# A change to a kernel

A Trainium2 kernel in raw Bass. Each change is traced through the code before it is run; then its result is given, and at the end why.

## The inputs

The reference program's inputs, by name, type and shape:

~~~text
x: float32 [4, 256, 256]
ctx_512: float32 [4, 256, 64]
g_xattn: float32 [1]
g_ffn: float32 [1]
L0_xattn_W0: float32 [8, 64, 32]
L0_xattn_a_self0: float32 [8, 32]
L0_xattn_a_neigh0: float32 [8, 32]
L0_xattn_b0: float32 [8, 32]
L0_xattn_W1: float32 [8, 256, 32]
L0_xattn_a_self1: float32 [8, 32]
L0_xattn_a_neigh1: float32 [8, 32]
L0_xattn_b1: float32 [8, 32]
L0_ffn_w_router: float32 [8, 256]
L0_ffn_wg: float32 [8, 640, 256]
L0_ffn_wu: float32 [8, 640, 256]
L0_ffn_wd: float32 [8, 256, 640]
L0_ffn_sg: float32 [2, 640, 256]
L0_ffn_su: float32 [2, 640, 256]
L0_ffn_sd: float32 [2, 256, 640]
~~~

## The kernel

This version passes the check below. Parts that the changes do not touch are left out, as marked.

~~~python
# ... lines 1 to 3 stand in the diff
F32 = mybir.dt.float32
BF16 = mybir.dt.bfloat16
U32 = mybir.dt.uint32
I32 = mybir.dt.int32
ALU = mybir.AluOpType
ACT = mybir.ActivationFunctionType
AX = mybir.AxisListType
P = 128
B, N, D = 4, 256, 256
F_IN = 64
HEADS, FO = 8, 32
E, NSH, I = 8, 2, 640
T = B * N
HV = N // P
TT = T // P
KC = D // P
IC = I // P
TOPK = 2
SLOT_TILES = TOPK * TT + E - 1
REGION = T + P
REGIONS = E + 1
ROW = D + 8
W_COL, ID_COL = D, D + 1
QUAD = 4
UNITS = HV * HEADS // QUAD
# ... lines 29 to 33 left out
GU = 2 * I
W_EXP = KC * GU + IC * D
GATE_CHUNKS = ((0, 256), (256, 256), (512, 128))
# ... lines 37 to 43 stand in the diff
PEELED = 4
ROUTED_LOOPS = (SLOT_TILES - 1 - PEELED) // SLOTS_IN
N_PARAMS = 2 * LAYERS * D + 2
QUADS = HEADS // QUAD
ORDER = ((0, 0), (1, 0), (2, 0), (0, 1), (3, 0), (1, 1), (2, 1), (3, 1))
STREAM = len(ORDER)
ALL_UNITS = STREAM * UNITS
LAST = STREAM - 1
PAIR = 2
# ... lines 53 to 67 left out
def filler_slots(w):
    if w < FIRST_FILL:
        return ()
    if w < SECOND_FILL:
        first = 2 * (w - FIRST_FILL) - 1
        return tuple((0, s) if 0 <= s < PIECES + len(DOWNS) else None for s in (first, first + 1))
# ... lines 74 to 79 stand in the diff
def build(nc, x, ctx_t, w0, w1, params, bias_t, w_router, w_experts, slots, out):
    with ExitStack() as stack:
        def sb(name, shape, dt=F32):
            return stack.enter_context(nc.sbuf_tensor(name, shape, dt))[(slice(None),) * len(shape)]
        def bank(name, shape, dt=F32):
            return stack.enter_context(nc.psum_tensor(name, shape, dt))[(slice(None),) * len(shape)]
# ... lines 86 to 92 stand in the diff
        router_w = sb("router_w", [P, KC, E])
        tanh_gates = sb("tanh_gates", [P, 2])
        hidden = sb("hidden", [P, NSH * IC * N])
        hid_shared = hidden.rearrange("p (e i n) -> p e i n", e=NSH, i=IC)
        hid = hidden[:, 0:2 * I].rearrange("p (s i) -> p s i", s=2)
        hid_t = hidden[:, 2 * I:4 * I].rearrange("p (s i n) -> p s i n", s=2, i=IC)
        gate_tanh = sb("gate_tanh", [P, 3, N])
        gate_silu = sb("gate_silu", [P, 3, N])
        y_sb = sb("y_sb", [P, HV, D])
        tile_in = sb("tile_in", [P, SLOTS_IN, ROW])
        tile_t = sb("tile_t", [P, 2, KC, P])
        w1_sb = sb("w1_sb", [P, KC, D])
# ... lines 105 to 107 left out
        def carve(shape, dt=F32):
            n = 1
            for s in shape[1:]:
                n *= s
            n = n if dt == F32 else (n + 1) // 2
            a = scratch_at[0]
            scratch_at[0] = a + n
            assert scratch_at[0] <= E * W_EXP
            v = weights[:, a:a + n]
            if dt != F32:
                v = v.bitcast(dt)
            if len(shape) == 3:
                v = v.rearrange("p (a b) -> p a b", a=shape[1])
            return v
        x_in = [carve([P, HV, D]) if n < PAIR else sb(f"x_in{n}", [P, HV, D]) for n in range(B)]
# ... lines 123 to 131 left out
        feat = [carve([P, HV, D]) for c in range(PAIR)]
        parts_t = [carve([P, N], BF16) for c in range(PAIR)]
        rest = carve([P, N])
        logits = carve([P, AHEAD, QUAD * N])
        probs_t = carve([P, 2, QUAD * HV * P])
        neg_max = carve([P, AHEAD, QUAD])
        sums = carve([P, PAIR, HV * HEADS])
        o_inv = carve([P, HV * HEADS])
        invb = carve([P, QUADS, N])
        bias = carve([P, 3, LAYERS * QUADS])
        stats = [carve([P, HV, 8]) for c in range(PAIR)]
        att = carve([P, QUADS, N])
        inv_wide = att.rearrange("p a (h f) -> p (a h) f", f=FO)
# ... lines 145 to 150 stand in the diff
        def bias_col(kind, layer, quad):
            a = layer * QUADS + quad
            return bias[:, kind, a:a + 1]
        ps_z = bank("ps_z", [P, 2, 512])
        ps_pt = bank("ps_pt", [P, QUAD * HV * P])
        ps_y = ps_pt.rearrange("p (h c d) -> p h c d", h=HV, c=PAIR)
        ps_f = bank("ps_f", [P, 512])
        ps_t = bank("ps_t", [P, 512])
        ps_o = bank("ps_o", [P, 512])
        ps_gu = bank("ps_gu", [P, 512])
        ps_chunk = (ps_gu, ps_z[:, 0, :], ps_z[:, 1, :])
        ld_w0, ld_w1, ld_router = sem("ld_w0"), sem("ld_w1"), sem("ld_router")
        ld_params0, ld_params = sem("ld_params0"), sem("ld_params")
        ld_x = [sem(f"ld_x{n}") for n in range(B)]
        ld_ctx = [sem(f"ld_ctx{c}") for c in range(PAIR)]
        ld_shared = sem("ld_shared")
        ld_expert = [sem(f"ld_expert{e}") for e in range(E)]
        const_step, ident_ready = sem("const_step"), sem("ident_ready")
        pick8_ready, pick_ready, ramp_ready = sem("pick8_ready"), sem("pick_ready"), sem("ramp_ready")
        gates_ready, prod_ready, wa_step, wa_ready = sem("gates_ready"), sem("prod_ready"), sem("wa_step"), sem("wa_ready")
        dstep, bn_ready, var_ready, inv_ready, mask_ready = sem("dstep"), sem("bn_ready"), sem("var_ready"), sem("inv_ready"), sem("mask_ready")
        mask_step = sem("mask_step")
        pool_passed = sem("pool_passed")
        node_scores, feat_ready, feat_copied, parts_ready = sem("node_scores"), sem("feat_ready"), sem("feat_copied"), sem("parts_ready")
        z_ready, z_copied, bent_ready, max_ready = sem("z_ready"), sem("z_copied"), sem("bent_ready"), sem("max_ready")
        probs_ready, probs_turned = sem("probs_ready"), sem("probs_turned")
        probs_copied = sem("probs_copied")
        o_ready, o_read, exp_ready = sem("o_ready"), sem("o_read"), sem("exp_ready")
        sums_inverted, invb_turned, invb_copied = sem("sums_inverted"), sem("invb_turned"), sem("invb_copied")
        h0_ready, h1_ready, h1_turned, h1_read = sem("h0_ready"), sem("h1_ready"), sem("h1_turned"), sem("h1_read")
        ld_bias, bias_ready = sem("ld_bias"), sem("bias_ready")
        x_norm_ready, x_norm_turned, x_norm_copied = sem("x_norm_ready"), sem("x_norm_turned"), sem("x_norm_copied")
        rows_copied, router_ready, router_exped = sem("rows_copied"), sem("router_ready"), sem("router_exped")
        both_ready, ranks_ready, ranks_read = sem("both_ready"), sem("ranks_ready"), sem("ranks_read")
        sent_ready, st_rows = sem("sent_ready"), sem("st_rows")
        gu_ready, tanh_ready, silu_ready, hid_ready = sem("gu_ready"), sem("tanh_ready"), sem("silu_ready"), sem("hid_ready")
        y_ready, y_saved, st_base = sem("y_ready"), sem("y_saved"), sem("st_base")
        fill_step, st_fill, table_ready = sem("fill_step"), sem("st_fill"), sem("table_ready")
        r_gu, r_tanh, r_silu, r_hid = sem("r_gu"), sem("r_tanh"), sem("r_silu"), sem("r_hid")
        r_ht, r_htc, r_y, r_ysb = sem("r_ht"), sem("r_htc"), sem("r_y"), sem("r_ysb")
        r_ld = [sem(f"r_ld{i}") for i in range(SLOTS_IN)]
        r_xt, r_xtc, r_add = sem("r_xt"), sem("r_xtc"), sem("r_add")
        w_exp = weights.rearrange("p (e w) -> p e w", e=E + NSH)
        router_exp = sb("router_exp", [P, HV, E])
        score_r = sb("score_r", [P, HV, E])
        sel = sb("sel", [P, TOPK, HV * E])
        both_bf = sb("both_bf", [P, HV * E], BF16)
        tmp_r = sb("tmp_r", [P, HV * E])
        best = sb("best", [P, TOPK, HV])
        top_r = sb("top_r", [P, HV])
# ... lines 201 to 207 stand in the diff
        cmp_r = sb("cmp_r", [P, SLOT_TILES * E])
        start_r = sb("start_r", [P, SLOT_TILES])
        expert_f = sb("expert_f", [P, SLOT_TILES])
        expert_i = sb("expert_i", [P, SLOT_TILES], I32)
        row_i = sb("row_i", [P, SLOT_TILES], I32)
        ramp_pri = sb("ramp_pri", [P, E])
        ramp_region = sb("ramp_region", [P, E])
        ramp_128 = sb("ramp_128", [P, TT])
        ramp_tile = sb("ramp_tile", [P, SLOT_TILES])
# ... lines 217 to 224 left out
        def _(sp):
            def load_ctx(n):
                sp.dma_start(ctx_sb[n % PAIR][0:F_IN, :], ctx_t[n]).then_inc(ld_ctx[n % PAIR], 16)
            def load_x(n):
                sp.dma_start(x_in[n], x[n * N:(n + 1) * N, :].rearrange("(h p) d -> p h d", p=P)).then_inc(ld_x[n], 16)
# ... lines 230 to 237 left out
            sp.dma_start(w1_sb, w1.rearrange("(k p) n -> p k n", p=P)).then_inc(ld_w1, 16)
            sp.dma_start(bias[:, 0, :], bias_t).then_inc(ld_bias, 16)
            sp.dma_start(router_w, w_router.rearrange("(k p) e -> p k e", p=P)).then_inc(ld_router, 16)
            for n in range(PAIR, B):
                load_x(n)
            for n in range(PAIR, B):
                sp.wait_ge(feat_ready, n - PAIR + 1)
                load_ctx(n)
            sp.dma_start(w_exp[:, E:E + NSH, :], w_experts[E:E + NSH].rearrange("e p w -> p e w")).then_inc(ld_shared, 16)
            sp.wait_ge(fill_step, 3)
            fill = pad_row.rearrange("p (o r) -> p o r", o=1).to_broadcast([P, REGION // P, ROW])
            for e in range(REGIONS):
                sp.dma_start(slots[e * REGION:(e + 1) * REGION, :].rearrange("(k p) r -> p k r", p=P), fill).then_inc(st_fill, 16)
            sp.dma_start(out[T:T + P, :], zero_row).then_inc(st_fill, 16)
            for e in range(E - LATE):
# ... lines 253 to 258 stand in the diff
            sp.wait_ge(table_ready, 1)
            def load_tile(j, slot):
                row = sp.value_load(row_i[0:1, bass.ds(j, 1)], min_val=0, max_val=REGION * REGIONS - P)
                sp.dma_start(tile_in[:, slot, :], slots[bass.ds(row, P), :]).then_inc(r_ld[slot], 16)
            for j in range(SLOTS_IN):
                load_tile(j, j)
            FULL = SLOT_TILES // SLOTS_IN - 1
            with sp.Fori(1, 1 + FULL) as q:
                for s in range(SLOTS_IN):
                    j = SLOTS_IN * q + s
                    sp.wait_ge(r_add, 16 * (j - SLOTS_IN + 1))
                    load_tile(j, s)
            for j in range(SLOTS_IN * (1 + FULL), SLOT_TILES):
                sp.wait_ge(r_add, 16 * (j - SLOTS_IN + 1))
                load_tile(j, j % SLOTS_IN)
            sp.wait_ge(r_add, 16 * SLOT_TILES)
        @block.gpsimd
        def _(pool):
# ... lines 277 to 291 left out
            pool.memset(ones_bf, 1.0).then_inc(ramp_ready, 1)
            pool.memset(below, 1.0).then_inc(const_step, 1)
            pool.wait_ge(const_step, 5)
            pool.affine_select(out=below, in_=below, compare_op=ALU.is_gt, fill=0.0, base=0,
                               pattern=[[1, P]], channel_multiplier=-1).then_inc(ramp_ready, 1)
            for ramp, step, first, mult in ((ramp_pri, -1, E, 0), (ramp_128, P, 0, 0), (ramp_tile, 1, 0, 0),
                                            (ramp_region, REGION, 0, 0), (next_row, REGION, 0, 0), (token_id, P, 0, 1)):
                pool.iota(ramp, pattern=[[step, ramp.shape[1]]], base=first, channel_multiplier=mult,
                          allow_small_or_imprecise_dtypes=True).then_inc(ramp_ready, 1)
            pool.memset(zero_row, 0.0).then_inc(fill_step, 1)
            pool.memset(pad_row, 0.0).then_inc(fill_step, 1)
# ... lines 303 to 327 stand in the diff
                    pool.tensor_scalar(mask[n][:, half, :], x_in[n][:, half, :], stats[c][:, half, 6:7], stats[c][:, half, 7:8],
                                       ALU.subtract, ALU.mult).then_inc(mask_step, 1)
                pool.wait_ge(mask_step, HV * (n + 1))
                pool.tensor_scalar(mask[n], mask[n], 1.0, MASK, ALU.subtract, ALU.mult).then_inc(mask_ready, 1)
            for n in range(B):
# ... lines 333 to 338 left out
                        pool.tensor_tensor(wa_prod[1 + k].rearrange("p a (h f) -> p a h f", f=FO),
                                           w1_sb[:, k, :].rearrange("p (s h f) -> p s h f", s=1, h=HEADS).to_broadcast([P, SIDES, HEADS, FO]),
                                           a_of[:, 1], ALU.mult).then_inc(prod_ready, 1)
# ... lines 342 to 354 stand in the diff
                pool.sem_inc(pool_passed, 1)
                pool.indirect_dma_start(
                    out=out, out_offset=bass.IndirectOffsetOnAxis(ap=tile_in[:, slot, ID_COL:ID_COL + 1].bitcast(U32), axis=0),
                    in_=y_sb[:, y_slot, :], in_offset=None, compute_op=ALU.add).then_inc(r_add, 16)
                pool.wait_ge(r_add, 16 * (j + 1))
            with pool.Fori(0, SLOT_TILES // SLOTS_IN) as q:
                for s in range(SLOTS_IN):
                    add_tile(SLOTS_IN * q + s, s, s % 2)
            for j in range(SLOT_TILES - SLOT_TILES % SLOTS_IN, SLOT_TILES):
                add_tile(j, j % SLOTS_IN, j % 2)
        @block.tensor
        def _(pe):
# ... lines 367 to 402 left out
            def scores(w):
                L, u = w // UNITS, w % UNITS
                half, quad = u // 2, u % 2
                v = parts_t[L % PAIR]
                if u == 0:
                    pe.wait_ge(parts_ready, L + 1)
                if w > 0:
                    pe.wait_ge(z_copied, w)
                for pair in range(QUAD // 2):
                    h = quad * QUAD + 2 * pair
                    pe.matmul(ps_z[:, pair, :], v[0:PART_ROWS, half * P:(half + 1) * P],
                              pick_self[0:PART_ROWS, h:h + 2, :], start=True, stop=False, skip_group_check=True)
                    for i in range(2):
                        mm = pe.matmul(ps_z[:, pair, i * N:(i + 1) * N], pick_neigh[0:PART_ROWS, h + i, :],
                                       v[0:PART_ROWS, :], start=False, stop=True, skip_group_check=True)
                mm.then_inc(z_ready, 1)
# ... lines 419 to 425 left out
            def weigh(w):
                L, u = w // UNITS, w % UNITS
                half, quad = u // 2, u % 2
# ... lines 429 to 442 left out
            def turn_rows(src, done):
                for half in range(HV):
                    for k in range(KC):
                        mm = pe.transpose(ps_t[:, (k * HV + half) * P:(k * HV + half + 1) * P],
                                          src[:, half, k * P:(k + 1) * P], ident)
                mm.then_inc(done, 1)
            def spread_inverse(L):
# ... lines 450 to 453 left out
                for quad in range(QUADS):
                    for half in range(HV):
                        a = half * HEADS + quad * QUAD
                        v = inv_wide[:, a:a + QUAD, :].rearrange("p h f -> p (h f)")
                        mm = pe.transpose(ps_f[:, quad * N + half * P:quad * N + (half + 1) * P], v, ident)
                mm.then_inc(invb_turned, 1)
            def turn_h1(L):
                n = ORDER[L][0]
                pe.wait_ge(h1_ready, n + 1)
                for half in range(HV):
                    for quad in range(QUADS):
                        mm = pe.transpose(ps_t[:, half * D + quad * P:half * D + (quad + 1) * P],
                                          elu[L % PAIR][:, quad, half * P:(half + 1) * P], ident)
# ... lines 467 to 473 stand in the diff
                    for k in range(KC):
                        mm = pe.matmul(dst[:, half * E:(half + 1) * E], x_norm_t[n % PAIR][:, k, half * P:(half + 1) * P],
                                       router_w[:, k, :], start=(k == 0), stop=(k == KC - 1))
                mm.then_inc(router_ready, 1)
            def ranks(n, dst):
                pe.wait_ge(both_ready, n + 1)
                first, second = both_bf[:, 0:E], both_bf[:, E:2 * E]
                pe.matmul(dst[:, 0:E], below, first, start=True, stop=True)
                pe.matmul(dst[:, E:2 * E], below, second, start=True, stop=False)
                pe.matmul(dst[:, E:2 * E], ones_bf, first, start=False, stop=True)
                pe.matmul(dst[:, 2 * E:3 * E], ones_bf, first, start=True, stop=False)
                pe.matmul(dst[:, 2 * E:3 * E], ones_bf, second, start=False, stop=True).then_inc(ranks_ready, 1)
            def gate_up(n, i, dst):
                base = (E + i // IC) * W_EXP
                for part, col in enumerate(gate_col(i % IC)):
                    for k in range(KC):
                        a = base + k * GU + col
                        mm = pe.matmul(dst[:, part * N:(part + 1) * N], weights[:, a:a + P],
                                       x_norm_t[n % PAIR][:, k, :], start=(k == 0), stop=(k == KC - 1))
                mm.then_inc(gu_ready, 1)
            def down(n, half, e, dst):
                for i in range(IC):
                    a = (E + e) * W_EXP + KC * GU + i * D
                    mm = pe.matmul(dst, hid_shared[:, e, i, half * P:(half + 1) * P], weights[:, a:a + D],
# ... lines 498 to 510 stand in the diff
                    gate_up(n, piece, ps_gu)
                else:
                    half, e = DOWNS[piece - PIECES]
                    if piece == PIECES:
                        pe.wait_ge(hid_ready, PIECES * (n + 1))
                    down(n, half, e, ps_gu[:, half * D:(half + 1) * D])
# ... lines 517 to 520 left out
            features(0)
            pe.wait_ge(pick_ready, 2)
# ... lines 523 to 530 stand in the diff
                slots_now = filler_slots(w)
                turn(w)
                if u == 2 and second_layer(L - 1):
                    pe.wait_ge(parts_ready, min(L + 2, STREAM))
                    if w > PLACE_FIRST:
                        pe.wait_ge(ranks_read, 1)
# ... lines 537 to 539 left out
                if slots_now and slots_now[0]:
                    filler(slots_now[0])
                if u != 0 and w + UNITS < ALL_UNITS:
                    scores(w + UNITS)
# ... lines 544 to 549 left out
                if w == PLACE_FIRST:
                    pe.wait_ge(parts_ready, STREAM)
                    ranks(0, ps_t)
                if slots_now and slots_now[1]:
                    filler(slots_now[1])
# ... lines 555 to 558 left out
                if u == 0 and w + UNITS < ALL_UNITS:
                    scores(w + UNITS)
# ... lines 561 to 585 stand in the diff
            pe.wait_ge(invb_copied, STREAM)
            ranks(1, ps_f)
            shared_piece(1, FILLED + 1)
            pe.wait_ge(x_norm_copied, 3)
            turn_h1(LAST)
            for i in range(FILLED + 2, PIECES):
                shared_piece(1, i)
                if i == FILLED + 2:
# ... lines 594 to 615 stand in the diff
                if not isinstance(j, int) or j >= 1:
                    pe.wait_ge(r_xtc, j)
                for k in range(KC):
                    mm = pe.transpose(ps_t[:, k * P:(k + 1) * P], tile_in[:, r % SLOTS_IN, k * P:(k + 1) * P], ident)
                mm.then_inc(r_xt, 1)
            def gate_chunk(q, r, c, off):
                j = SLOTS_IN * q + r
                c0, cw = GATE_CHUNKS[c]
# ... lines 624 to 631 left out
                mm.then_inc(r_gu, 1)
# ... lines 633 to 635 left out
            def turn_hidden(q, r):
                j = SLOTS_IN * q + r
                pe.wait_ge(r_hid, 3 * j + 3)
                if not isinstance(j, int) or j >= 1:
                    pe.wait_ge(r_htc, j)
                for i in range(IC):
                    mm = pe.transpose(ps_pt[:, i * P:(i + 1) * P], hid[:, r % 2, i * P:(i + 1) * P], ident)
                mm.then_inc(r_ht, 1)
            def down_tile(q, r):
                j = SLOTS_IN * q + r
                off = expert_at(q, r)
                pe.wait_ge(r_htc, j + 1)
                if not isinstance(j, int) or j >= 1:
                    pe.wait_ge(r_ysb, j)
                for i in range(IC):
                    mm = pe.matmul(ps_o[:, 0:D], hid_t[:, r % 2, i, :],
                                   weights[:, bass.ds(off + (KC * GU + i * D), D)], start=(i == 0), stop=(i == IC - 1))
                mm.then_inc(r_y, 1)
            def step(q, r):
                s = SLOTS_IN * q + r
                inner = not isinstance(s, int)
# ... lines 657 to 680 stand in the diff
            act.dma_start(w0_sb[0:F_IN, :], w0).then_inc(ld_w0, 16)
            act.dma_start(ctx_sb[0][0:F_IN, :], ctx_t[0]).then_inc(ld_ctx[0], 16)
# ... lines 683 to 688 left out
            act.activation(tanh_gates, gates, ACT.Tanh).then_inc(gates_ready, 1)
# ... lines 690 to 694 left out
            def copy_scores(w):
                act.wait_ge(z_ready, w + 1)
                act.activation(logits[:, w % AHEAD, :], ps_z.rearrange("p a n -> p (a n)"), ACT.Copy).then_inc(z_copied, 1)
            def exponent(w):
                L, u = w // UNITS, w % UNITS
                act.wait_ge(max_ready, w + 1)
                for i in range(QUAD):
                    v = logits[:, w % AHEAD, i * N:(i + 1) * N]
                    s = u * QUAD + i
                    ins = act.activation(v, v, ACT.Exp, bias=neg_max[:, w % AHEAD, i:i + 1], scale=-1.0,
                                         accum_out=sums[:, L % PAIR, s:s + 1])
                ins.then_inc(probs_ready, 1)
            def copy_turned(w):
                act.wait_ge(probs_turned, w + 1)
                act.activation(probs_t[:, w % 2, :], ps_pt, ACT.Copy).then_inc(probs_copied, 1)
# ... lines 710 to 719 left out
            def copy_x_norm(n):
                act.wait_ge(x_norm_turned, n + 1)
                act.activation(x_norm_t[n % PAIR].rearrange("p k n -> p (k n)"), ps_t, ACT.Copy).then_inc(x_norm_copied, 1)
            def router_exponent(n, src):
# ... lines 724 to 726 left out
                act.activation(router_exp, src[:, 0:HV * E].rearrange("p (a e) -> p a e", a=HV), ACT.Exp, scale=-1.0).then_inc(router_exped, 1)
            def tanh_piece(n, i, s):
                act.wait_ge(gu_ready, PIECES * n + i + 1)
                act.activation(gate_tanh[:, s, :], ps_chunk[s][:, 0:N], ACT.Tanh, scale=0.5).then_inc(tanh_ready, 1)
            def store_base(n):
                act.wait_ge(y_saved, n + 1)
                act.dma_start(out[n * N:(n + 1) * N, :].rearrange("(h p) d -> p h d", p=P), y_sb).then_inc(st_base, 16)
# ... lines 734 to 742 stand in the diff
                if w + 3 < ALL_UNITS:
                    copy_scores(w + 3)
                if u == 0 and L > 0:
                    copy_inverse(L - 1)
                if w in COPY_X_NORM:
# ... lines 748 to 768 stand in the diff
            elu_exponent(LAST)
            for i in range(FILLED + 1, PIECES):
                shared_tanh(1, i)
                if i == FILLED + 2:
# ... lines 773 to 775 left out
            for n in range(PAIR, B):
                for i in range(PIECES):
# ... lines 778 to 784 stand in the diff
            def step(q, r):
# ... lines 786 to 802 stand in the diff
                    step(q, r)
            for s in range(PEELED + SLOTS_IN * ROUTED_LOOPS, SLOT_TILES + 1):
                step(0, s)
        @block.vector
        def _(dve):
# ... lines 808 to 830 left out
            def row_stats(src, c, nth):
                for half in range(HV):
                    dve.bn_stats(stats[c][:, half, 0:6], src[:, half, :]).then_inc(bn_ready, 1)
# ... lines 834 to 837 left out
                dve.tensor_scalar(stats[c][:, :, 7:8], stats[c][:, :, 7:8], EPS, None, ALU.add).then_inc(var_ready, 1)
# ... lines 839 to 850 left out
            def mask_max(w):
# ... lines 852 to 855 left out
                dve.wait_ge(z_copied, w + 1)
# ... lines 857 to 869 left out
            def divide(L):
# ... lines 871 to 873 left out
                dve.tensor_tensor(att, ps_o.rearrange("p (a n) -> p a n", a=QUADS), invb, ALU.mult).then_inc(o_read, 1)
# ... lines 875 to 885 left out
            def add_attention(n):
                dve.wait_ge(h1_turned, n + 1)
                dve.scalar_tensor_tensor(out=x_in[n], in0=ps_t.rearrange("p (h d) -> p h d", h=HV), scalar=tanh_gates[:, 0:1],
                                         in1=x_in[n], op0=ALU.mult, op1=ALU.add).then_inc(h1_read, 1)
                dve.wait_ge(h1_read, n + 1)
                row_stats(x_in[n], n % PAIR, B + n)
# ... lines 892 to 901 stand in the diff
                dve.scalar_tensor_tensor(out=gate_silu[:, s, 0:w], in0=gate_tanh[:, s, 0:w], scalar=1.0, in1=gate,
                                         op0=ALU.add, op1=ALU.mult).then_inc(ready_silu, 1)
# ... lines 904 to 906 left out
            def shared_piece(n, i, s):
                silu_up(PIECES * n + i, tanh_ready, silu_ready, hid_ready, s, N, ps_chunk[s][:, 0:N],
                        ps_chunk[s][:, N:2 * N], hid_shared[:, i // IC, i % IC, :])
            def save_base(n, src):
                dve.wait_ge(y_ready, n + 1)
                if n > 0:
                    dve.wait_ge(st_base, 16 * n)
                dve.scalar_tensor_tensor(out=y_sb, in0=src, scalar=tanh_gates[:, 1:2], in1=x_in[n],
                                         op0=ALU.mult, op1=ALU.add).then_inc(y_saved, 1)
# ... lines 916 to 936 left out
            def place(n, src):
                c = n % PAIR
                link(dve.tensor_tensor(top_r, best[:, 0, :], best[:, 1, :], ALU.add))
# ... lines 940 to 942 left out
                dve.tensor_tensor(next_row, next_row, src[:, HV * E:(HV + 1) * E], ALU.add).then_inc(ranks_read, 1)
                dve.wait_ge(ranks_read, n + 1)
# ... lines 945 to 957 stand in the diff
                link(dve.tensor_tensor(ev, fill_r.rearrange("p (e o) -> p e o", o=1).to_broadcast([P, E, TT]),
                                       ramp_128.rearrange("p (o t) -> p o t", o=1).to_broadcast([P, E, TT]), ALU.is_gt))
# ... lines 960 to 967 left out
                ramp_over = ramp_tile.rearrange("p (t o) -> p t o", o=1).to_broadcast([P, SLOT_TILES, E])
                link(dve.tensor_tensor(cv, over_tiles(tiles_r[:, prev, :], SLOT_TILES), ramp_over, ALU.is_le))
                link(dve.tensor_reduce(expert_f, cv, AX.X, ALU.add))
                dve.tensor_scalar(expert_i, expert_f, float(E - 1), None, ALU.min)
                link(dve.tensor_tensor(cv, cv, over_tiles(tiles_r[:, 0, :], SLOT_TILES), ALU.mult))
                link(dve.tensor_reduce(start_r, cv, AX.X, ALU.add))
                link(dve.tensor_tensor(start_r, ramp_tile, start_r, ALU.subtract))
                link(dve.tensor_scalar(start_r, start_r, float(P), None, ALU.mult))
                dve.scalar_tensor_tensor(out=row_i, in0=expert_f, scalar=float(REGION), in1=start_r,
# ... lines 977 to 985 stand in the diff
            mask_max(0)
            mask_stats(1)
# ... lines 988 to 990 left out
            for w in range(ALL_UNITS):
                L, u = w // UNITS, w % UNITS
                slots_now = filler_slots(w)
# ... lines 994 to 997 left out
                if w + 3 < ALL_UNITS:
# ... lines 999 to 1008 left out
                if w == 2:
                    project_second(2)
                    dve.wait_ge(gates_ready, 1)
                    dve.wait_ge(ramp_ready, RAMPS)
# ... lines 1013 to 1041 left out
            tail_piece(1, FILLED + 4)
            place(2, ps_o)
            save_base(1, ps_y[:, :, 1, :])
            for n in range(PAIR, B):
                for i in range(PIECES):
# ... lines 1047 to 1050 left out
                        choose(3, 1)
                    if n == PAIR and i == 6:
                        place(3, ps_o)
# ... lines 1054 to 1060 stand in the diff
                        ps_chunk[c][:, cw:2 * cw], hid[:, r % 2, c0:c0 + cw])
            def scale_output(q, r):
                j = SLOTS_IN * q + r
                dve.wait_ge(r_y, j + 1)
                if not isinstance(j, int) or j >= 2:
                    dve.wait_ge(r_add, 16 * (j - 1))
                dve.tensor_scalar(y_sb[:, r % 2, :], ps_o[:, 0:D], tile_in[:, r % SLOTS_IN, W_COL:W_COL + 1], None, ALU.mult
                                  ).then_inc(r_ysb, 1)
# ... lines 1069 to 1082 stand in the diff
                    step(q, r)
            for s in range(PEELED + SLOTS_IN * ROUTED_LOOPS, SLOT_TILES + 2):
                step(0, s)
def kernel(x, ctx_512, g_xattn, g_ffn, L0_xattn_W0, L0_xattn_a_self0, L0_xattn_a_neigh0, L0_xattn_b0,
           L0_xattn_W1, L0_xattn_a_self1, L0_xattn_a_neigh1, L0_xattn_b1, L0_ffn_w_router, L0_ffn_wg,
           L0_ffn_wu, L0_ffn_wd, L0_ffn_sg, L0_ffn_su, L0_ffn_sd):
    import numpy as np
    import concourse.bacc as bacc
    from concourse import mybir
    from concourse.bass_utils import run_bass_kernel_spmd
    def expert_rows(gate, up, down):
# ... lines 1094 to 1097 left out
        for c0, cw in GATE_CHUNKS:
# ... lines 1099 to 1116 left out
    args = {n: nc.dram_tensor(n, a.shape, mybir.dt.from_np(a.dtype), kind="ExternalInput").ap()
            for n, a in arrays.items()}
    args["slots"] = nc.dram_tensor("slots", (REGIONS * REGION, ROW), mybir.dt.float32, kind="Internal").ap()
    args["out"] = nc.dram_tensor("out", (T + P, D), mybir.dt.float32, kind="ExternalOutput").ap()
# ... lines 1121 to 1123 left out
~~~

## The check

Each version is built for the chip and then run in the instruction-level simulator with its race detector on. The run must end, and the outputs must be finite and agree with the reference within bounds. A version can fail by a data race, a semaphore race, a deadlock, NaN or inf, wrong values, a read of memory that it has not written, or a refusal by the build. The simulator fills memory that was never written with NaN and refuses most reads of bytes that still belong to an earlier tile.

## Change 1, to the kernel above

~~~diff
--- before.py
+++ after.py
@@ -1,3 +1,4 @@
+import itertools
 from contextlib import ExitStack
 import concourse.bass as bass
 from concourse import mybir
@@ -37,7 +38,7 @@
 PARTS = 3
 SIDES = 2
 PART_ROWS = 32 * PARTS
-RAMPS = 12
+RAMPS = 16
 PIECES = NSH * IC
 DOWNS = ((0, 0), (0, 1), (1, 0), (1, 1))
 SLOTS_IN = 6
@@ -74,6 +75,8 @@
     first = 2 * (w - SECOND_FILL) - 1
     return tuple((1, s) if s >= 0 else None for s in (first, first + 1))
 FILLED = 2 * (ALL_UNITS - SECOND_FILL) - 1
+def piece_bank(n, i):
+    return (PIECES * (n - 1) + i) % 3 if n > 0 else 0
 def gate_col(i):
     c0, cw = GATE_CHUNKS[i * P // 256]
     return 2 * c0 + i * P - c0, 2 * c0 + cw + i * P - c0
@@ -86,7 +89,7 @@
         def sem(name):
             return stack.enter_context(nc.semaphore(name))
         weights = sb("weights", [P, (E + NSH) * W_EXP])
-        rows = [[sb(f"rows{c}{k}", [P, HV, ROW]) for k in range(TOPK)] for c in range(PAIR)]
+        late_rows = [[sb(f"rows{n}{k}", [P, HV, ROW]) for k in range(TOPK)] for n in range(PAIR, B)]
         x_norm_t = [sb(f"x_norm_t{c}", [P, KC, N]) for c in range(PAIR)]
         att_exp = sb("att_exp", [P, HV, D])
         ident = sb("ident", [P, P])
@@ -145,6 +148,7 @@
         elu = [carve([P, QUADS, N]) for c in range(PAIR)]
         h0_t = [carve([P, KC, N]) for n in range(PAIR)] + [
             v.rearrange("p (k n) -> p k n", k=KC) for v in (spare_in[:, 2 * HV * D:3 * HV * D], spare_t)]
+        rows = [[carve([P, HV, ROW]) for k in range(TOPK)] for n in range(PAIR)] + late_rows
         wa_prod = [att_exp] + elu
         a_of = params_sb[:, 0:2 * LAYERS * D].rearrange("p (l s h f) -> p l s h f", l=LAYERS, s=SIDES, h=HEADS)
         gates = params_sb[:, 2 * LAYERS * D:2 * LAYERS * D + 2]
@@ -201,7 +205,7 @@
         before = sb("before", [P, HV * E])
         next_row = sb("next_row", [P, E])
         pos_f = sb("pos_f", [P, TOPK, HV])
-        pos = sb("pos", [P, PAIR, TOPK, HV], U32)
+        pos = sb("pos", [P, B, TOPK, HV], U32)
         token_id = sb("token_id", [P, HV])
         fill_r = sb("fill_r", [P, E])
         tiles_r = sb("tiles_r", [P, 3, E])
@@ -253,6 +257,7 @@
                 sp.dma_start(w_exp[:, e, :], w_experts[e]).then_inc(ld_expert[e], 16)
             sp.wait_ge(x_norm_ready, HV * B)
             sp.wait_ge(y_saved, PAIR)
+            sp.wait_ge(st_rows, 16 * TOPK * HV * PAIR)
             for e in range(E - LATE, E):
                 sp.dma_start(w_exp[:, e, :], w_experts[e]).then_inc(ld_expert[e], 16)
             sp.wait_ge(st_rows, 16 * TOPK * TT)
@@ -303,25 +308,25 @@
             pool.wait_ge(fill_step, 2)
             pool.iota(pad_row[:, ID_COL:ID_COL + 1].bitcast(I32), pattern=[[0, 1]], base=T,
                       channel_multiplier=1).then_inc(fill_step, 1)
-            for c in range(PAIR):
+            for n in range(B):
                 for k in range(TOPK):
-                    pool.memset(rows[c][k][:, :, ID_COL + 1:ROW], 0.0).then_inc(ramp_ready, 1)
+                    pool.memset(rows[n][k][:, :, ID_COL + 1:ROW], 0.0).then_inc(ramp_ready, 1)
             def power(nth, c):
                 pool.wait_ge(var_ready, nth + 1)
                 pool.tensor_tensor(stats[c][:, :, 7:8], stats[c][:, :, 7:8], minus_half.rearrange("p (a o) -> p a o", o=1),
                                    ALU.pow).then_inc(inv_ready, 1)
-            def copy_rows(n, c):
+            def copy_rows(n):
                 pool.wait_ge(x_norm_ready, HV * n + HV)
                 pool.sem_inc(pool_passed, 1)
-                pool.tensor_copy(rows[c][1][:, :, 0:D], rows[c][0][:, :, 0:D]).then_inc(rows_copied, 1)
-            def send_rows(n, c):
+                pool.tensor_copy(rows[n][1][:, :, 0:D], rows[n][0][:, :, 0:D]).then_inc(rows_copied, 1)
+            def send_rows(n):
                 pool.wait_ge(sent_ready, n + 1)
                 pool.sem_inc(pool_passed, 1)
                 for k in range(TOPK):
                     for half in range(HV):
                         pool.indirect_dma_start(
-                            out=slots, out_offset=bass.IndirectOffsetOnAxis(ap=pos[:, c, k, half:half + 1], axis=0),
-                            in_=rows[c][k][:, half, :], in_offset=None).then_inc(st_rows, 16)
+                            out=slots, out_offset=bass.IndirectOffsetOnAxis(ap=pos[:, n, k, half:half + 1], axis=0),
+                            in_=rows[n][k][:, half, :], in_offset=None).then_inc(st_rows, 16)
             def make_mask(n, c):
                 pool.wait_ge(inv_ready, n + 1)
                 for half in range(HV):
@@ -342,13 +347,13 @@
             for n in range(B):
                 if n == 2:
                     pool.wait_ge(st_fill, 16 * (REGIONS + 1))
-                    send_rows(0, 0)
+                    send_rows(0)
                 if n == 3:
-                    send_rows(1, 1)
+                    send_rows(1)
                 power(B + n, n % PAIR)
-                copy_rows(n, n % PAIR)
+                copy_rows(n)
             for n in range(PAIR, B):
-                send_rows(n, n % PAIR)
+                send_rows(n)
             pool.wait_ge(st_base, 16 * B)
             def add_tile(j, slot, y_slot):
                 pool.wait_ge(r_ysb, j + 1)
@@ -467,7 +472,7 @@
                 mm.then_inc(h1_turned, 1)
             def turn_x_norm(n):
                 pe.wait_ge(x_norm_ready, HV * (n + 1))
-                turn_rows(rows[n % PAIR][0], x_norm_turned)
+                turn_rows(rows[n][0], x_norm_turned)
             def router(n, dst):
                 pe.wait_ge(x_norm_copied, n + 1)
                 for half in range(HV):
@@ -498,13 +503,25 @@
                                    start=(e == 0 and i == 0), stop=(e == NSH - 1 and i == IC - 1))
                 if half == HV - 1 and e == NSH - 1:
                     mm.then_inc(y_ready, 1)
+            def shared_piece(n, i):
+                m = PIECES * (n - 1) + i
+                if i == 0:
+                    pe.wait_ge(x_norm_copied, n + 1)
+                if m == 0:
+                    pe.wait_ge(y_saved, 1)
+                if m == 1:
+                    pe.wait_ge(z_copied, ALL_UNITS)
+                if m >= 3:
+                    pe.wait_ge(hid_ready, PIECES * n + i - 2)
+                gate_up(n, i, ps_chunk[piece_bank(n, i)])
             def filler(slot):
                 n, piece = slot
+                if n > 0:
+                    shared_piece(n, piece)
+                    return
                 if piece == 0:
                     pe.wait_ge(ld_shared, 16)
                     pe.wait_ge(x_norm_copied, n + 1)
-                    if n > 0:
-                        pe.wait_ge(y_saved, n)
                 if piece < PIECES:
                     if piece > 0:
                         pe.wait_ge(hid_ready, PIECES * n + piece)
@@ -523,8 +540,8 @@
             scores(0)
             score_nodes(1)
             scores(1)
+            scores(2)
             features(1)
-            scores(2)
             scores(3)
             for w in range(ALL_UNITS):
                 L, u = w // UNITS, w % UNITS
@@ -561,25 +578,13 @@
                 if w in TURN_X_NORM:
                     pe.wait_ge(h1_read, TURN_X_NORM[w] + 1)
                     turn_x_norm(TURN_X_NORM[w])
-            def shared_piece(n, i):
-                m = PIECES * (n - 1) + i - FILLED
-                if i == 0:
-                    pe.wait_ge(x_norm_copied, n + 1)
-                if m == 0:
-                    pe.wait_ge(hid_ready, PIECES + FILLED)
-                if m == 1:
-                    pe.wait_ge(z_copied, ALL_UNITS)
-                if m >= 3:
-                    pe.wait_ge(hid_ready, PIECES * n + i - 2)
-                gate_up(n, i, ps_chunk[m % 3])
-            def shared_down(n, e):
+            def shared_down(n, e, half):
                 pe.wait_ge(hid_ready, PIECES * n + IC * (e + 1))
-                if e == 0:
+                if e == 0 and half == 0:
                     pe.wait_ge(probs_copied, ALL_UNITS)
                     if n > PAIR:
                         pe.wait_ge(y_saved, n - 1)
-                for half in range(HV):
-                    down(n, half, e, ps_y[:, half, n % PAIR, :])
+                down(n, half, e, ps_y[:, half, n % PAIR, :])
             weigh(ALL_UNITS - 1)
             turn_x_norm(2)
             shared_piece(1, FILLED)
@@ -594,22 +599,23 @@
                     pe.wait_ge(ranks_read, 2)
                     router(2, ps_f)
             turn_x_norm(3)
-            shared_down(1, 0)
+            for half in range(HV):
+                shared_down(1, 0, half)
             pe.wait_ge(o_read, STREAM)
             ranks(2, ps_o)
-            shared_down(1, 1)
+            for half in range(HV):
+                shared_down(1, 1, half)
             pe.wait_ge(router_exped, 3)
             router(3, ps_f)
-            for n in range(PAIR, B):
-                for i in range(PIECES):
-                    shared_piece(n, i)
-                    if n == PAIR and i == 5:
-                        pe.wait_ge(ranks_read, 3)
-                        ranks(3, ps_o)
-                for e in range(NSH):
-                    shared_down(n, e)
-            for e in range(E):
-                pe.wait_ge(ld_expert[e], 16)
+            for i in range(PIECES):
+                shared_piece(2, i)
+                if i == 5:
+                    pe.wait_ge(ranks_read, 3)
+                    ranks(3, ps_o)
+            for e, half in itertools.product(range(NSH), range(HV)):
+                shared_down(2, e, half)
+            for i in range(PIECES):
+                shared_piece(3, i)
             def turn_in(q, r):
                 j = SLOTS_IN * q + r
                 pe.wait_ge(r_ld[r % SLOTS_IN], 16 * (q + r // SLOTS_IN + 1))
@@ -657,24 +663,31 @@
                 off = expert_at(q, r) if inner or s < SLOT_TILES else None
                 if off is not None:
                     gate_chunk(q, r, 0, off)
-                if inner or s >= 2:
-                    down_tile(q, r - 2)
+                if inner or s + 1 < SLOT_TILES:
+                    turn_in(q, r + 1)
+                if inner or s >= 1:
+                    turn_hidden(q, r - 1)
                 if off is not None:
                     gate_chunk(q, r, 1, off)
                     gate_chunk(q, r, 2, off)
-                if inner or s + 1 < SLOT_TILES:
-                    turn_in(q, r + 1)
-                if inner or 1 <= s <= SLOT_TILES:
-                    turn_hidden(q, r - 1)
+                if inner or s >= 1:
+                    down_tile(q, r - 1)
+            for half in range(HV):
+                shared_down(3, 0, half)
+            shared_down(3, 1, 0)
             pe.wait_ge(table_ready, 1)
+            turn_in(0, 0)
+            shared_down(3, 1, 1)
+            for e in range(E):
+                pe.wait_ge(ld_expert[e], 16)
+            step(0, 0)
             pe.wait_ge(y_saved, B)
-            turn_in(0, 0)
-            for s in range(PEELED):
+            for s in range(1, PEELED):
                 step(0, s)
             with pe.Fori(0, ROUTED_LOOPS) as q:
                 for r in range(PEELED, PEELED + SLOTS_IN):
                     step(q, r)
-            for s in range(PEELED + SLOTS_IN * ROUTED_LOOPS, SLOT_TILES + 2):
+            for s in range(PEELED + SLOTS_IN * ROUTED_LOOPS, SLOT_TILES + 1):
                 step(0, s)
         @block.scalar
         def _(act):
@@ -734,9 +747,9 @@
             copy_features(0)
             copy_scores(0)
             copy_scores(1)
+            exponent(0)
+            copy_scores(2)
             copy_features(1)
-            copy_scores(2)
-            exponent(0)
             for w in range(ALL_UNITS):
                 L, u = w // UNITS, w % UNITS
                 slots_now = filler_slots(w)
@@ -748,21 +761,21 @@
                     copy_x_norm(COPY_X_NORM[w])
                 if u == 2 and 2 <= L + 1 < STREAM:
                     copy_features(L + 1)
-                copy_turned(w)
                 if w + 1 < ALL_UNITS:
                     exponent(w + 1)
                 if slots_now and slots_now[0] and slots_now[0][1] < PIECES:
-                    tanh_piece(slots_now[0][0], slots_now[0][1], 0)
+                    tanh_piece(*slots_now[0], piece_bank(*slots_now[0]))
                 if u == 1 and L > 0:
                     elu_exponent(L - 1)
+                copy_turned(w)
                 if w in COPY_X_NORM:
                     router_exponent(COPY_X_NORM[w], ps_t)
                 if slots_now and slots_now[1] and slots_now[1][1] < PIECES:
-                    tanh_piece(slots_now[1][0], slots_now[1][1], 0)
+                    tanh_piece(*slots_now[1], piece_bank(*slots_now[1]))
                 if w == SECOND_FILL:
                     store_base(0)
             def shared_tanh(n, i):
-                tanh_piece(n, i, (PIECES * (n - 1) + i - FILLED) % 3)
+                tanh_piece(n, i, piece_bank(n, i))
             copy_inverse(LAST)
             copy_x_norm(2)
             shared_tanh(1, FILLED)
@@ -778,7 +791,10 @@
                     shared_tanh(n, i)
                     if i == 0:
                         store_base(n - 1)
-            store_base(B - 1)
+            def tanh_chunk(s, c):
+                cw = GATE_CHUNKS[c][1]
+                act.wait_ge(r_gu, 3 * s + c + 1)
+                act.activation(gate_tanh[:, c, 0:cw], ps_chunk[c][:, 0:cw], ACT.Tanh, scale=0.5).then_inc(r_tanh, 1)
             def copy_in(q, r):
                 act.wait_ge(r_xt, SLOTS_IN * q + r + 1)
                 act.activation(tile_t[:, r % 2, :, :].rearrange("p a b -> p (a b)"), ps_t[:, 0:D], ACT.Copy).then_inc(r_xtc, 1)
@@ -786,17 +802,20 @@
                 s = SLOTS_IN * q + r
                 inner = not isinstance(s, int)
                 if inner or s < SLOT_TILES:
-                    for c, (c0, cw) in enumerate(GATE_CHUNKS):
-                        act.wait_ge(r_gu, 3 * s + c + 1)
-                        act.activation(gate_tanh[:, c, 0:cw], ps_chunk[c][:, 0:cw], ACT.Tanh, scale=0.5).then_inc(r_tanh, 1)
+                    tanh_chunk(s, 0)
                 if inner or s + 1 < SLOT_TILES:
                     copy_in(q, r + 1)
                 if inner or s >= 1:
                     act.wait_ge(r_ht, s)
                     act.activation(hid_t[:, (r - 1) % 2, :, :].rearrange("p a b -> p (a b)"), ps_pt[:, 0:I], ACT.Copy
                                    ).then_inc(r_htc, 1)
+                if inner or s < SLOT_TILES:
+                    tanh_chunk(s, 1)
+                    tanh_chunk(s, 2)
             copy_in(0, 0)
-            for s in range(PEELED):
+            step(0, 0)
+            store_base(B - 1)
+            for s in range(1, PEELED):
                 step(0, s)
             with act.Fori(0, ROUTED_LOOPS) as q:
                 for r in range(PEELED, PEELED + SLOTS_IN):
@@ -892,10 +911,8 @@
             def normalise(n):
                 c = n % PAIR
                 dve.wait_ge(inv_ready, B + n + 1)
-                if n >= PAIR:
-                    dve.wait_ge(st_rows, 16 * TOPK * HV * (n - PAIR + 1))
                 for half in range(HV):
-                    dve.tensor_scalar(rows[c][0][:, half, 0:D], x_in[n][:, half, :], stats[c][:, half, 6:7], stats[c][:, half, 7:8],
+                    dve.tensor_scalar(rows[n][0][:, half, 0:D], x_in[n][:, half, :], stats[c][:, half, 6:7], stats[c][:, half, 7:8],
                                       ALU.subtract, ALU.mult).then_inc(x_norm_ready, 1)
             def silu_up(n, ready_tanh, ready_silu, ready_hid, s, w, gate, up, dst):
                 dve.wait_ge(ready_tanh, n + 1)
@@ -945,13 +962,13 @@
                 dve.wait_ge(rows_copied, n + 1)
                 for k in range(TOPK):
                     link(dve.tensor_tensor(best[:, k, :], best[:, k, :], top_r, ALU.mult))
-                    dve.tensor_scalar(rows[c][k][:, :, W_COL:W_COL + 1], best[:, k, :].rearrange("p (t o) -> p t o", o=1),
+                    dve.tensor_scalar(rows[n][k][:, :, W_COL:W_COL + 1], best[:, k, :].rearrange("p (t o) -> p t o", o=1),
                                       tanh_gates[:, 1:2], None, ALU.mult)
-                    dve.tensor_copy(rows[c][k][:, :, ID_COL:ID_COL + 1].bitcast(I32), token_id.rearrange("p (t o) -> p t o", o=1))
+                    dve.tensor_copy(rows[n][k][:, :, ID_COL:ID_COL + 1].bitcast(I32), token_id.rearrange("p (t o) -> p t o", o=1))
                     link(dve.tensor_tensor(sel[:, k, :], sel[:, k, :], before, ALU.mult))
                     link(dve.tensor_reduce(pos_f[:, k, :], te(sel[:, k, :]), AX.X, ALU.add))
                 link(dve.tensor_scalar(token_id, token_id, float(N), None, ALU.add))
-                dve.tensor_copy(pos[:, c, :, :], pos_f).then_inc(sent_ready, 1)
+                dve.tensor_copy(pos[:, n, :, :], pos_f).then_inc(sent_ready, 1)
             def make_table():
                 ev = cmp_r[:, 0:E * TT].rearrange("p (e t) -> p e t", e=E)
                 link(dve.tensor_tensor(fill_r, next_row, ramp_region, ALU.subtract))
@@ -977,9 +994,9 @@
                                          op0=ALU.mult, op1=ALU.add).then_inc(table_ready, 1)
             def filled_piece(slot):
                 if slot and slot[1] < PIECES:
-                    shared_piece(slot[0], slot[1], 0)
+                    shared_piece(*slot, piece_bank(*slot))
             def tail_piece(n, i):
-                shared_piece(n, i, (PIECES * (n - 1) + i - FILLED) % 3)
+                shared_piece(n, i, piece_bank(n, i))
             project_first()
             mask_stats(0)
             split_scores(0)
@@ -1054,7 +1071,6 @@
                     if n == PAIR and i == 7:
                         make_table()
                 save_base(n, ps_y[:, :, n % PAIR, :])
-            dve.wait_ge(st_base, 16 * B)
             def hidden_chunk(q, r, c):
                 c0, cw = GATE_CHUNKS[c]
                 silu_up(3 * (SLOTS_IN * q + r) + c, r_tanh, r_silu, r_hid, c, cw, ps_chunk[c][:, 0:cw],
@@ -1069,14 +1085,16 @@
             def step(q, r):
                 s = SLOTS_IN * q + r
                 inner = not isinstance(s, int)
-                if inner or s < SLOT_TILES:
-                    hidden_chunk(q, r, 0)
                 if inner or s >= 2:
                     scale_output(q, r - 2)
                 if inner or s < SLOT_TILES:
+                    hidden_chunk(q, r, 0)
                     hidden_chunk(q, r, 1)
                     hidden_chunk(q, r, 2)
-            for s in range(PEELED):
+            for s in range(2):
+                step(0, s)
+            dve.wait_ge(st_base, 16 * B)
+            for s in range(2, PEELED):
                 step(0, s)
             with dve.Fori(0, ROUTED_LOOPS) as q:
                 for r in range(PEELED, PEELED + SLOTS_IN):
~~~

### Trace

1. Hunks in order.
- `itertools` is imported.
- `RAMPS` 12→16.
- `piece_bank` chooses among ps_gu, ps_z[0], ps_z[1].
- `rows` for n=0,1 is carved from `weights`, and `late_rows` for n=2,3 is plain SBUF.
- `pos` is indexed by n of B.
- SP gains `wait_ge(st_rows, 16 * TOPK * HV * PAIR)` before the late expert loads.
- Pool: memsets for four n; copy_rows and send_rows are indexed by n.
- PE: turn_x_norm reads rows[n]; shared_piece moves up and also serves as filler; scores(2) goes before features(1); shared_down is split by half; shared_down(3), turn_in(0,0) and step(0,0) are interleaved; down_tile now handles r-1.
- ACT: the prologue, copy_turned, the tanh chunks and store_base(3) move.
- DVE: normalise loses its st_rows wait; place uses rows[n] and pos[n]; the st_base wait follows step 1; scale_output comes first in a step.

2. Is RAMPS right? The old memsets gave PAIR*TOPK = 4 increments, the new ones give B*TOPK = 8. 12 + 4 = 16 agrees.

3. Space. Plain SBUF keeps four row buffers of 528 words. `pos` goes from 8 to 16 words, +32 bytes. Scratch gains 4*528 = 2112 words against the 30720-word assert. The start of the carve and lines 123 to 131 are left out, so no total can be formed.

4. Who touches rows[0] and rows[1] before the late experts may cover them? The accesses are the Pool memset, DVE normalise, PE turn_x_norm, the Pool copy, the DVE W_COL/ID_COL writes in place, and the send DMAs. y_saved ≥ 2 covers the PE reads, because save_base(1) depends on x_norm_t of n=1. The Pool copy comes before rows_copied, which place waits for, and place comes before the sends. Only the send DMAs remain, and they rest on the new `sp.wait_ge(st_rows, 128)`.

5. Does 128 name the first eight sends? send_rows(0) and send_rows(1) are 4 DMAs each, 64 + 64 = 128. send_rows(2) increments the same st_rows. Before the change, normalise(2) waited for 64 and normalise(3) for 128. Pool's copy_rows(3) waits x_norm_ready 8, which comes from normalise(3), so send_rows(2) could be issued only after 128 had been reached. That chain is now gone. Pool runs send_rows(1), power, copy_rows(3), then `pool.wait_ge(sent_ready, 3)` and send_rows(2), with no wait on st_rows between. sent_ready 3 comes from place(2), which has no st_rows wait in its printed lines.

6. Can another gate of the SP wait restore it? SP waits x_norm_ready 8 and y_saved 2. On DVE, `place(2, ps_o)` stands before `save_base(1, ...)`, so y_saved 2 is reached after sent_ready 3. Send 9 may therefore be issued before SP even looks. The Trainium skill's DMA page says a SWDGE DMA posts +1 from each of 16 engines independently, and that two DMAs in flight on one semaphore can let a later one's early completions fill the count. If send 8 has landed on 12 engines, the count stands at 124, and four of send 9's increments make 128. SP would then load a late expert over rows[1] while send 8 still reads it. The wait can be met by different increments, and nothing printed orders them.

7. The final wait, 16*TOPK*TT = 256, is the full total and stays unambiguous, but it stands after those loads.

8. Filler banks. UNITS = 4, ALL_UNITS = 32. The tail uses FILLED+4 ≤ 9, so FILLED ≤ 5 and SECOND_FILL ≥ 29. Piece (1,1) is then issued at w ≥ 30. It waits z_copied 32, which ACT supplies by copy_scores(31) at w=28. No deadlock. Piece 3 returns to bank 0 and waits hid_ready 11, that is piece 0 consumed. Piece (2,0) has m=10, bank 1, as (1,7) had, and waits hid_ready 18. ACT and DVE use the same piece_bank.

9. shared_down(3) in ps_y. Its columns share banks with n=2, which save_base(2) reads. It waits hid_ready 35, and DVE writes that piece after save_base(2) in its queue. The later wait for hid_ready 40 also clears ps_gu and ps_z for gate_chunk.

10. turn_in(0,0) before shared_down(3,1,1). It needs table_ready and r_ld[0]. SP needs st_rows 256 and no y_saved 4, and place(3) and make_table run during n=2. No cycle. ps_t was released by x_norm_copied 4, awaited in shared_piece(3,0). `hid` overlaps hid_shared, but DVE writes it only after r_gu, whose matmul follows the last down in PE order.

11. Routed steps. At s=1 PE waits y_saved 4 before turn_hidden(0) rewrites ps_pt. down_tile(0) waits r_htc 1, which ACT gives in step 1 after tanh_chunk(1,0), copy_in(2) and r_ht 1, all issued earlier by PE. At s=10, down_tile(9) waits r_ysb 9, from scale_output(8) at the head of DVE step 10, which needs r_y 9 from PE step 9. hid_t parity: hid_t[9%2] was last read by down_tile(7) in step 8. Last: PE s=23 runs turn_hidden(22) and down_tile(22); DVE s=24 scales 22. expert_at is left out.

12. y_sb. The first scale_output is at DVE step 2, after st_base 64. store_base(3) follows ACT step 0 and needs only y_saved 4, already issued by DVE. Closed.

13. Prologue. exponent(0) waits max_ready 1, given by mask_max(0), which needs z_copied 1. ACT already gave that. scores(3) waits z_copied 3, so it is only delayed. Moving copy_turned(w) later leaves weigh(w-1) its probs_copied w from the previous trip.

14. Weighing. Banks, buffers and routed counts close on the printed lines. The intermediate wait on st_rows does not: removing normalise's waits lets sends of n=2 overlap sends of n=1 on one semaphore. The ambiguous wait would be met before any resulting overwrite of rows[1], so a semaphore race is the expected first report, with a data race as its consequence. The doubt is whether the checker treats DMAs of one Pool queue as completing in order; the Trainium skill gives no such order.

Verdict before the run: it fails with a semaphore race (chance of passing: 40 in 100).

### Result

The version failed with a semaphore race.

~~~text
SemaphoreRace: SP (I-84) waits for semaphore $169 st_rows >= 128, which can be met by Pool (I-505) (incremented it to 16), Pool (I-508) (incremented it to 32), Pool (I-511) (incremented it to 48), Pool (I-514) (incremented it to 64), Pool (I-524) (incremented it to 80), Pool (I-527) (incremented it to 96), Pool (I-530) (incremented it to 112), Pool (I-533) (incremented it to 128) and also by Pool (I-524) (incremented it to 80), Pool (I-527) (incremented it to 96), Pool (I-530) (incremented it to 112), Pool (I-533) (incremented it to 128), Pool (I-543) (incremented it to 144), Pool (I-546) (incremented it to 160), Pool (I-549) (incremented it to 176), Pool (I-552) (incremented it to 192): on hardware the wait may pass after either.
~~~

## Trying a fix

Steps 5 and 6 found it. Pool I-505 to I-514 are `send_rows(0)`, I-524 to I-533 `send_rows(1)`, I-543 to I-552 `send_rows(2)`; the last four can stand in for the first at `st_rows >= 128`. Pool must see 128 before `send_rows(2)`.

~~~diff
--- before.py
+++ after.py
@@ -353,4 +353,5 @@
                 power(B + n, n % PAIR)
                 copy_rows(n)
+            pool.wait_ge(st_rows, 16 * TOPK * HV * PAIR)
             for n in range(PAIR, B):
                 send_rows(n)
~~~

The first eight sends give exactly 128, and every later increment now follows Pool's own wait, hence also the increments that SP counts. Those eight were issued earlier in Pool's queue, so no cycle arises. The final wait for 256 takes all sixteen sends. No buffer or count changes. The remaining risk is a second fault, in left-out lines or in the moved routed steps, that the first report hid. Chance of passing: 85 in 100.

The patched version passed the check.

The run confirms that the wait closes the race and that no second fault shows in the simulator; it was not run on a chip. The patch cures the fault. It gives up the overlap of `send_rows(2)` with the first eight sends, while DVE's `normalise` stays free of waits on `st_rows`. "Pool must see 128" is too strong: a separate semaphore for the later sends would also make 128 unambiguous.

## Why change 1 failed

The Trainium skill's DMA page gives the rule: DMAs in flight on one semaphore can fill each other's count. Before the change, the deleted `dve.wait_ge(st_rows, 16 * TOPK * HV * (n - PAIR + 1))` kept the sends of n = 2 behind the first eight. A chip is exposed to the early pass too. Where the late experts' columns cover `rows[0]` or `rows[1]`, expert weights could then overwrite rows that a send still reads. The start of the carve and the value of `LATE` are left out, so that overlap rests on lines not printed, and the corruption was not run.

The trace in hindsight. Steps 5 and 6 decided it and hold: the removed DVE waits of 64 and 128, then `place(2, ps_o)` ahead of `save_base(1, ...)`. The partial-increment case holds on recount: 7·16 + 12 = 124, plus 4 = 128. The message names a coarser case, made of whole sends. The result settles step 14's doubt for this wait: the checker does not take the increments of these Pool DMAs on `st_rows` as landing in order. Step 7 is borne out by arithmetic, 16·2·8 = 256 being the full total, and by the patched version, which keeps that wait and passes. Step 3 formed no total for want of the carve's start, step 11 lacked `expert_at`, and step 13 rests on left-out lines of `weigh` and `mask_max`. The patched version clears those places only for the build and the simulator.

To carry over. When a change deletes an order that held back DMAs on a semaphore, or adds a wait for part of its total, list every DMA that increments it and check whether a later one can be issued before that partial count is complete; if so, the count does not name the earlier DMAs.
